# Two graph-attention layers with layer norm, ReLU, masking and residuals

A Trainium2 kernel in raw Bass, and a series of changes to it. Each change is traced through the code, then its result is given.

The kernel runs 64 graphs of 128 nodes through two attention layers as one pipeline of 128 graph passes, with layer 0's rows kept in the DRAM tensor `x1`. Every engine runs the same step sequence over block `n` and position `g`, and in step `4n + g` it works on several graphs at once: normalising graphs four and five ahead, projecting the current block, and scoring, turning and attending graphs five to eight steps behind. The sync queue loads, restacks and stores; Pool makes the normalisation factors, biases, shifts and residual sums; the scalar and vector engines split values into fp16 high and low parts; the tensor engine does the products and transposes. PSUM banks and SBUF buffers are reused by parity or by `k % 4`. Counting semaphores, most with targets computed by the methods of `Slot`, order reuse across engines.

## The inputs

The reference program's inputs, by name, type and shape:

~~~text
x: float32 [64, 128, 384]
adj: float32 [64, 128, 128]
L0_gnn_Wq: float32 [384, 384]
L0_gnn_bq: float32 [384]
L0_gnn_Wk: float32 [384, 384]
L0_gnn_bk: float32 [384]
L0_gnn_Wv: float32 [384, 384]
L0_gnn_bv: float32 [384]
L0_gnn_beta: float32 []
L1_gnn_Wq: float32 [384, 384]
L1_gnn_Wk: float32 [384, 384]
L1_gnn_Wv: float32 [384, 384]
L1_gnn_bv: float32 [384]
L1_gnn_Wo: float32 [384, 384]
L1_gnn_bo: float32 [384]
~~~

## The kernel

This version passes the check below.

~~~python
from contextlib import ExitStack
import numpy as np
import concourse.bass as bass
from concourse import mybir
ALU = mybir.AluOpType
ACT = mybir.ActivationFunctionType
AX_X = mybir.AxisListType.X
F32 = mybir.dt.float32
F16 = mybir.dt.float16
P = 128
HEADS = 12
HD = 32
D = HEADS * HD
KT = D // P
GRAPHS = 64
BG = 4
BLOCKS = GRAPHS // BG
TOK = BG * P
UNIT = 4
UNITS = HEADS // UNIT
FIRST, LAST = range(0, UNITS - 1), range(UNITS - 1, UNITS)
ROWS = P // HD
VW = HD + 1
EPS = 1e-5
WSCALE = 16.0
PSCALE = 1024.0
MASKED = -(2.0**55)
LOWEST = -3.0e38
SCALES = [HD**-0.5 / WSCALE**2, D**-0.5 / WSCALE**2]
BOTH = 2 * BLOCKS
ATTEND = BG + 2
W_Q, W_K, W_V, W_O = range(4)
DMA = 16
class Slot:
    def __init__(self, i, c):
        self.i, self.c = i, c
    def nth(self, k, per=1, offset=0):
        return self.i * (2 * BG * per) + (per * (BG * self.c + k) + offset)
    def block(self, ahead, per=1, offset=0):
        return self.i * (2 * per) + (per * (self.c + ahead) + offset)
    def loaded(self, ahead):
        return (self.i + (self.c + ahead) // 2 + 1) * DMA
    def parity(self, ahead):
        return (self.c + ahead) % 2
def some(value):
    return not isinstance(value, int) or value > 0
def two_layers(nc, x, adj, weights, q_bias, k_bias, v_bias, beta, v1_bias, o_bias, out):
    x1 = nc.dram_tensor("x1", (GRAPHS, P, D), F32, kind="Internal").ap()
    rows_in = [x, x1]
    rows_out = [x1, out]
    with ExitStack() as ctx:
        def sb(name, shape, dt=F32):
            return ctx.enter_context(nc.sbuf_tensor(name, shape, dt))
        def sem(name):
            return ctx.enter_context(nc.semaphore(name))
        def bank(name):
            return ctx.enter_context(nc.psum_tensor(name, [P, 512], F32))
        ident = sb("ident", [P, P])
        w16 = sb("w16", [P, len(weights), 2, KT, D], F16)
        qk_bias = sb("qk_bias", [P, 2, KT])
        v_row = sb("v_row", [P, D])
        res_row = sb("res_row", [P, 2, D])
        beta_col = sb("beta_col", [P, 1])
        half_neg = sb("half_neg", [P, 1])
        xin = sb("xin", [P, 2, BG, D])
        xres = sb("xres", [P, 2, BG, D])
        stats = sb("stats", [P, 2, 6])
        mean_var = sb("mean_var", [P, 2, 2])
        var_eps = sb("var_eps", [P, 2])
        rstd = sb("rstd", [P, 2])
        neg_mean = sb("neg_mean", [P, 2])
        h_rows = sb("h_rows", [P, 2, D])
        hT = sb("hT", [P, 2, 2, KT, TOK], F16)
        qk16 = sb("qk16", [P, 2, 2, KT, TOK], F16)
        stack = sb("stack", [P, 2, 2, HEADS, TOK], F16)
        vals = sb("vals", [P, 2, BG, 2, HEADS, VW], F16)
        vals32 = sb("vals32", [P, 2, D])
        adj_in = sb("adj_in", [P, 2, BG, P])
        bias = sb("bias", [P, 2, BG, P])
        scores = sb("scores", [P, 2, HEADS, P])
        top = sb("top", [P, 4, HEADS])
        probsT = sb("probsT", [P, 2, 2, HEADS, P], F16)
        recip = sb("recip", [P, HEADS])
        zero_top = sb("zero_top", [P, HEADS])
        attn = sb("attn", [P, 2, D])
        attnT = sb("attnT", [P, 2, KT, P], F16)
        y = sb("y", [P, 4, D])
        ps_s = [bank("ps_s0"), bank("ps_s1")]
        ps_t = [bank("ps_t0"), bank("ps_t1")]
        ps_qk = bank("ps_qk")
        ps_v = bank("ps_v")
        ps_o = bank("ps_o")
        ps_turn = bank("ps_turn")
        s_w = [sem(f"s_w{n}") for n in range(3)]
        s_w_hi = sem("s_w_hi")
        s_w_lo = sem("s_w_lo")
        s_small = sem("s_small")
        s_consts = sem("s_consts")
        s_ones = sem("s_ones")
        s_qk_bias = sem("s_qk_bias")
        s_x = [sem(f"s_x{n}") for n in range(2 * BG)]
        s_stats = sem("s_stats")
        s_mean = sem("s_mean")
        s_ln = sem("s_ln")
        s_rstd = sem("s_rstd")
        s_h = sem("s_h")
        s_hT = sem("s_hT")
        s_hT_hi = sem("s_hT_hi")
        s_hT_lo = sem("s_hT_lo")
        s_xres = sem("s_xres")
        s_qk = sem("s_qk")
        s_qk_hi = sem("s_qk_hi")
        s_qk_lo = sem("s_qk_lo")
        s_stack = [[sem(f"s_stack{w}{n}") for n in range(2)] for w in range(2)]
        s_v = sem("s_v")
        s_vals = sem("s_vals")
        s_v_hi = sem("s_v_hi")
        s_v_lo = sem("s_v_lo")
        s_adj = [sem("s_adj0"), sem("s_adj1")]
        s_bias_part = sem("s_bias_part")
        s_bias = sem("s_bias")
        s_s = sem("s_s")
        s_top = sem("s_top")
        s_t = sem("s_t")
        s_probs_hi = sem("s_probs_hi")
        s_probs_lo = sem("s_probs_lo")
        s_shift = sem("s_shift")
        s_exp = sem("s_exp")
        s_o = sem("s_o")
        s_recip = sem("s_recip")
        s_sum = sem("s_sum")
        s_y = sem("s_y")
        s_guard = sem("s_guard")
        s_keep = sem("s_keep")
        s_attn = sem("s_attn")
        s_aT = sem("s_aT")
        s_aT_hi = sem("s_aT_hi")
        s_aT_lo = sem("s_aT_lo")
        s_last = sem("s_last")
        s_out = sem("s_out")
        s_store = [sem(f"s_store{n}") for n in range(4)]
        def weight(layer, which, part, kt):
            return w16[:, 3 * layer + which, part, kt, :]
        w_stages = [rows.rearrange("p a b -> p (a b)")[:, 0:KT * D]
                    for rows in (scores[:, 0, :, :], scores[:, 1, :, :], xres[:, 1, :, :])]
        w_at = [0, 1, 2, 0, 1, 0, 1]
        w_before = [0, 0, 0, 1, 2, 4, 5]
        def layer_of(n, k):
            return (BG * n + k) // GRAPHS if 0 <= BG * n + k < 2 * GRAPHS else None
        def two_qk_banks(n, g):
            return n == 0 or n == 1 and g < ATTEND + 1 - BG
        def qk_bank(n, g, j):
            return ps_o if j == 1 and two_qk_banks(n, g) else ps_qk
        def weights_of_step(n, g):
            if n == -1:
                return range(g, g + 1) if g < 3 else range(0)
            return range(3 + g, 4 + g) if n == 0 else range(0)
        def program(eng, step):
            def slot(s, n):
                for g in range(BG):
                    step(s, n, g)
            slot(Slot(-1, 1), -1)
            for n in range(4):
                slot(Slot(n // 2, n % 2), n)
            with eng.Fori(2, BLOCKS // 2 - 1) as i:
                for c in range(2):
                    slot(Slot(i, c), 4 + c)
            for n in range(BLOCKS - 2, BLOCKS + 4):
                slot(Slot(n // 2, n % 2), n)
            with eng.Fori(BLOCKS // 2 + 2, BLOCKS - 1) as i:
                for c in range(2):
                    slot(Slot(i, c), BLOCKS + 4 + c)
            for n in range(BOTH - 2, BOTH + 2):
                slot(Slot(n // 2, n % 2), n)
        half = TOK // 2
        whole, former, latter = slice(0, TOK), slice(0, half), slice(half, TOK)
        pieces = [((0, whole), (1, former)), ((2, whole), (1, latter)),
                  ((3, whole), (4, former)), ((5, whole), (4, latter))]
        stacked = 4 * ROWS * DMA
        block = ctx.enter_context(nc.Block())
        @block.sync
        def _(sp):
            def value(v):
                return v if isinstance(v, int) else sp.snap(v)
            def load_x(s, n, k):
                q, r = divmod(k, BG)
                layer = layer_of(n, k)
                at = value(s.nth(k, 1, -GRAPHS * layer))
                freed = value(s.nth(k - 2 * BG + 1))
                if layer == 1:
                    stored = value(s.nth(k - r - GRAPHS, DMA // 4, DMA))
                if some(freed):
                    sp.wait_ge(s_xres, freed)
                    sp.nop(nofuse=True)
                    sp.wait_ge(s_h, freed)
                    sp.nop(nofuse=True)
                if layer == 1:
                    sp.wait_ge(s_store[r], stored)
                    sp.nop(nofuse=True)
                sp.dma_start(xin[:, s.parity(q), r, :], rows_in[layer][at]).then_inc(s_x[BG * s.parity(q) + r], DMA)
            def load_adj(s, n, ahead):
                at = value(s.block(ahead, BG, -GRAPHS * layer_of(n + ahead, 0)))
                freed = value(s.nth(BG * (ahead - 1)))
                if some(freed):
                    sp.wait_ge(s_bias, freed)
                    sp.nop(nofuse=True)
                sp.dma_start(adj_in[:, s.parity(ahead), :, :],
                             adj[bass.ds(at, BG)].rearrange("g n m -> n g m")) \
                    .then_inc(s_adj[s.parity(ahead)], DMA)
            def stack_heads(s, which, ahead):
                split = value(s.nth(BG * ahead + BG // 2 * (which + 1), 2))
                freed = value(s.block(ahead - 1, UNITS * BG))
                sp.wait_ge(s_qk_lo, split)
                sp.nop(nofuse=True)
                if some(freed):
                    sp.wait_ge(s_s, freed)
                    sp.nop(nofuse=True)
                for r in range(4):
                    part = r // 2 if which == 0 else r % 2
                    for j in range(ROWS):
                        sp.dma_start(
                            stack[HD * r:HD * (r + 1), s.parity(ahead), which].rearrange(
                                "d (m j) t -> d m j t", j=ROWS)[:, :, j, :],
                            qk16[HD * j:HD * (j + 1), which, part, :, :]) \
                            .then_inc(s_stack[which][s.parity(ahead)], DMA)
            def load_weight(n):
                if w_before[n] > 0:
                    sp.wait_ge(s_w_lo, w_before[n])
                sp.dma_start(w_stages[w_at[n]].rearrange("p (t n) -> p t n", t=KT),
                             weights[n].rearrange("(t p) n -> p t n", p=P)).then_inc(s_w[w_at[n]], DMA)
            start = Slot(0, 0)
            load_x(start, 0, 0)
            load_weight(0)
            for k in range(1, BG):
                load_x(start, 0, k)
            load_weight(1)
            load_weight(2)
            sp.dma_start(beta_col[:, :], beta.unsqueeze(0).to_broadcast([P, 1])).then_inc(s_small, DMA)
            with nc.allow_non_contiguous_dma(reason="384 biases, once"):
                for n, b in enumerate((q_bias, k_bias)):
                    sp.dma_start(qk_bias[:, n, :], b.rearrange("(m p) -> p m", p=P)).then_inc(s_small, DMA)
            for dst, src in ((v_row[:, :], v1_bias), (res_row[:, 0, :], v_bias), (res_row[:, 1, :], o_bias)):
                sp.dma_start(dst, src.unsqueeze(0).to_broadcast([P, D])).then_inc(s_small, DMA)
            load_adj(start, 0, 0)
            for k in range(BG, 2 * BG):
                load_x(start, 0, k)
            load_adj(start, 0, 1)
            load_weight(3)
            load_weight(4)
            def step(s, n, g):
                if n < 0:
                    return
                if n == 0 and g in (1, 2):
                    load_weight(4 + g)
                if g == 0 and 0 < n <= BOTH:
                    stack_heads(s, 1, -1)
                if g == 2 and n < BOTH:
                    stack_heads(s, 0, 0)
                k = g - 1 + 2 * BG
                if layer_of(n, k) is not None and BG * n + k >= 2 * BG:
                    load_x(s, n, k)
                if g == 0 and 1 <= n < BOTH - 1:
                    load_adj(s, n, 1)
                k = g - ATTEND - 2
                if layer_of(n, k) is not None:
                    layer = layer_of(n, k)
                    at = value(s.nth(k, 1, -GRAPHS * layer))
                    summed = value(s.nth(k + 1))
                    sp.wait_ge(s_sum, summed)
                    sp.nop(nofuse=True)
                    sp.dma_start(rows_out[layer][at], y[:, k % 4, :]).then_inc(s_store[k % 4], DMA)
            program(sp, step)
            for n in range(4):
                sp.wait_ge(s_store[n], DMA * 2 * GRAPHS // 4)
                sp.nop(nofuse=True)
        @block.gpsimd
        def _(pool):
            nc.gpsimd.memset(ident[:, :], 1.0).then_inc(s_consts, 1)
            nc.gpsimd.memset(half_neg[:, :], -0.5).then_inc(s_consts, 1)
            pool.wait_ge(s_consts, 2)
            nc.gpsimd.affine_select(out=ident[:, :], in_=ident[:, :], compare_op=ALU.is_equal, fill=0.0,
                                    base=0, pattern=[[1, P]], channel_multiplier=-1).then_inc(s_consts, 1)
            def normaliser(s, k):
                b = k % 2
                pool.wait_ge(s_mean, s.nth(k + 1))
                if some(s.nth(k - 1)):
                    pool.wait_ge(s_h, s.nth(k - 1))
                pool.nop(nofuse=True)
                nc.gpsimd.tensor_scalar(var_eps[:, b:b + 1], mean_var[:, b, 1:2], EPS, 1.0, ALU.add, ALU.mult) \
                    .then_inc(s_ln, 1)
                pool.wait_ge(s_ln, s.nth(k, 2, 1))
                nc.gpsimd.tensor_tensor(rstd[:, b:b + 1], var_eps[:, b:b + 1], half_neg[:, :], ALU.pow) \
                    .then_inc(s_ln, 1)
                pool.wait_ge(s_ln, s.nth(k, 2, 2))
                pool.nop(nofuse=True)
                nc.gpsimd.tensor_scalar(neg_mean[:, b:b + 1], mean_var[:, b, 0:1], rstd[:, b:b + 1], -1.0,
                                        ALU.mult, ALU.mult).then_inc(s_rstd, 1)
            def make_bias(s, layer, g):
                b = s.parity(0)
                if g == 0:
                    pool.wait_ge(s_adj[b], s.loaded(0))
                if some(s.nth(g + 1 - 2 * BG)):
                    pool.wait_ge(s_top, s.nth(g + 1 - 2 * BG, UNITS))
                pool.nop(nofuse=True)
                a, o = adj_in[:, b, g], bias[:, b, g]
                if layer == 0:
                    nc.gpsimd.tensor_scalar(o, a, 0.0, MASKED, ALU.is_le, ALU.mult).then_inc(s_bias_part, 1)
                    nc.gpsimd.tensor_scalar(a, a, beta_col[:, 0:1], 0.0, ALU.mult, ALU.add).then_inc(s_bias_part, 1)
                    pool.wait_ge(s_bias_part, s.nth(g + 1, 2))
                    nc.gpsimd.tensor_tensor(o, o, a, ALU.add).then_inc(s_bias, 1)
                else:
                    nc.gpsimd.tensor_scalar(o, a, 2.0 / SCALES[1], 0.0, ALU.mult, ALU.add).then_inc(s_bias, 1)
            def residual(s, n, k):
                q, r = divmod(k, BG)
                pool.wait_ge(s_x[BG * s.parity(q) + r], s.loaded(q))
                if some(s.nth(k - 2 * BG + 1)):
                    pool.wait_ge(s_sum, s.nth(k - 2 * BG + 1))
                nc.gpsimd.tensor_tensor(xres[:, s.parity(q), r, :], xin[:, s.parity(q), r, :],
                                        res_row[:, layer_of(n, k), :], ALU.add).then_inc(s_xres, 1)
            normaliser(Slot(0, 0), 0)
            def scale_beta():
                pool.wait_ge(s_small, 6 * DMA)
                nc.gpsimd.tensor_scalar(beta_col[:, :], beta_col[:, :], 1.0 / SCALES[0], 0.0, ALU.mult, ALU.add) \
                    .then_inc(s_consts, 1)
                pool.wait_ge(s_consts, 4)
            def shift(s, k, units):
                pool.wait_ge(s_top, s.nth(k, UNITS, units.stop))
                heads = slice(UNIT * units.start, UNIT * units.stop)
                t = scores[:, k % 2, heads]
                nc.gpsimd.tensor_tensor(
                    t, t, top[:, k % 4, heads].unsqueeze(2).to_broadcast([P, heads.stop - heads.start, P]),
                    ALU.subtract).then_inc(s_shift, 1)
            def add_residual(s, n, k):
                q, r = divmod(k, BG)
                if layer_of(n, k) == 0:
                    pool.wait_ge(s_y, s.nth(k + 1))
                else:
                    pool.wait_ge(s_out, s.nth(k - GRAPHS + 1))
                nc.gpsimd.tensor_tensor(y[:, k % 4, :], y[:, k % 4, :], xres[:, s.parity(q), r, :], ALU.add) \
                    .then_inc(s_sum, 1)
            def step(s, n, g):
                if n == 0 and g == 0:
                    scale_beta()
                attends = layer_of(n, g - ATTEND) is not None
                if attends:
                    shift(s, g - ATTEND, FIRST)
                if layer_of(n, g - ATTEND - 2) == 0:
                    add_residual(s, n, g - ATTEND - 2)
                if layer_of(n, g + BG + 1) is not None:
                    normaliser(s, g + BG + 1)
                if attends:
                    shift(s, g - ATTEND, LAST)
                if n == 1 and g == 1:
                    pool.wait_ge(s_w_lo, 3)
                if layer_of(n, g - 1) is not None:
                    residual(s, n, g - 1)
                if 0 <= n < BOTH:
                    make_bias(s, layer_of(n, 0), g)
                if layer_of(n, g - ATTEND - 2) == 1:
                    add_residual(s, n, g - ATTEND - 2)
                if 0 <= n < BOTH:
                    if layer_of(n, 0) == 1:
                        pool.wait_ge(s_v_hi, s.nth(g + 1))
                        nc.gpsimd.tensor_tensor(vals[:, s.parity(0), g, 1, :, 0:HD],
                                                vals32[:, g % 2, :].rearrange("p (h d) -> p h d", h=HEADS),
                                                vals[:, s.parity(0), g, 0, :, 0:HD], ALU.subtract) \
                            .then_inc(s_v_lo, 1)
            program(pool, step)
        @block.scalar
        def _(act):
            def weight_high(n):
                act.wait_ge(s_w[w_at[n]], DMA * w_at[:n + 1].count(w_at[n]))
                nc.scalar.activation(w16[:, n, 0, :, :].rearrange("p t n -> p (t n)"), w_stages[w_at[n]], ACT.Copy,
                                     scale=WSCALE).then_inc(s_w_hi, 1)
            def probs_high(s, k, u):
                act.wait_ge(s_t, s.nth(k, UNITS, u + 1))
                if u == 0 and some(s.nth(k - 1)):
                    act.wait_ge(s_o, s.nth(k - 1))
                nc.scalar.activation(
                    probsT[:, k % 2, 0, UNIT * u:UNIT * (u + 1), :].rearrange("p h k -> p (h k)"),
                    ps_t[(UNITS * k + u) % 2][:, :], ACT.Copy, scale=PSCALE).then_inc(s_probs_hi, 1)
            def exponentials(s, k, units):
                part = 1 if units is FIRST else 2
                act.wait_ge(s_shift, s.nth(k, 2, part))
                t = scores[:, k % 2, UNIT * units.start:UNIT * units.stop]
                nc.scalar.activation(t, t, ACT.Exp).then_inc(s_exp, 1)
            def qk_high(s, n, g, j):
                tile, tokens = pieces[g][j]
                which, m = divmod(tile, KT)
                act.wait_ge(s_qk, s.nth(g, 2, j + 1))
                if m == 0 and some(s.block(0)):
                    act.wait_ge(s_stack[which][s.parity(-1)], s.loaded(-1) * (stacked // DMA))
                dst, src = qk16[:, which, 0, m, tokens], qk_bank(n, g, j)[:, tokens]
                if layer_of(n, 0) == 0:
                    nc.scalar.activation(dst, src, ACT.Identity, bias=qk_bias[:, which, m:m + 1]) \
                        .then_inc(s_qk_hi, 1)
                else:
                    nc.scalar.activation(dst, src, ACT.Copy).then_inc(s_qk_hi, 1)
            def step(s, n, g):
                if n == 0 and g == 0:
                    act.wait_ge(s_qk_bias, 2)
                projects = 0 <= n < BOTH
                now, lagged, late = (layer_of(n, g - ATTEND - lag) for lag in range(3))
                k = g + BG
                if layer_of(n, k) is not None:
                    q, r = divmod(k, BG)
                    act.wait_ge(s_rstd, s.nth(k + 1))
                    if some(s.nth(k - 1)):
                        act.wait_ge(s_hT, s.nth(k - 1))
                    b = k % 2
                    nc.scalar.activation(h_rows[:, b, :], xin[:, s.parity(q), r, :], ACT.Identity,
                                         bias=neg_mean[:, b:b + 1], scale=rstd[:, b:b + 1]).then_inc(s_h, 1)
                for m in weights_of_step(n, g):
                    weight_high(m)
                if lagged is not None:
                    for u in FIRST:
                        probs_high(s, g - ATTEND - 1, u)
                if projects:
                    qk_high(s, n, g, 0)
                k = g - ATTEND - 2
                if late == 1:
                    act.wait_ge(s_aT, s.nth(k, 1, 1 - GRAPHS))
                    nc.scalar.activation(attnT[:, 0, :, :],
                                         ps_turn[:, 0:D].rearrange("p (t k) -> p t k", t=KT), ACT.Copy) \
                        .then_inc(s_aT_hi, 1)
                if lagged is not None:
                    for u in LAST:
                        probs_high(s, g - ATTEND - 1, u)
                if now is not None:
                    exponentials(s, g - ATTEND, FIRST)
                if projects:
                    layer = layer_of(n, 0)
                    act.wait_ge(s_vals if layer else s_v, s.nth(g + 1))
                    if layer_of(n, g - 2 * BG) is not None:
                        act.wait_ge(s_o, s.nth(g - 2 * BG + 1))
                    src = vals32[:, g % 2, :] if layer else ps_v[:, 0:D]
                    nc.scalar.activation(vals[:, s.parity(0), g, 0, :, 0:HD],
                                         src.rearrange("p (h d) -> p h d", h=HEADS), ACT.Copy).then_inc(s_v_hi, 1)
                k = g - ATTEND - 2
                if late == 1:
                    act.wait_ge(s_last, s.nth(k - GRAPHS + 1))
                    act.wait_ge(s_store[k % 4], s.nth(k - k % 4, DMA // 4))
                    nc.scalar.activation(y[:, k % 4, :], ps_o[:, 0:D], ACT.Copy, scale=1.0 / WSCALE).then_inc(s_out, 1)
                k = g + BG
                if layer_of(n, k) is not None:
                    q, r = divmod(k, BG)
                    act.wait_ge(s_hT, s.nth(k + 1))
                    if g == 0 and n >= 1:
                        act.wait_ge(s_v, s.nth(0))
                    nc.scalar.activation(hT[:, s.parity(q), 0, :, P * r:P * (r + 1)],
                                         ps_turn[:, 0:D].rearrange("p (t k) -> p t k", t=KT), ACT.Relu) \
                        .then_inc(s_hT_hi, 1)
                if projects:
                    qk_high(s, n, g, 1)
                if now is not None:
                    exponentials(s, g - ATTEND, LAST)
            program(act, step)
        @block.vector
        def _(dve):
            def weight_low(n):
                dve.wait_ge(s_w_hi, n + 1)
                nc.vector.scalar_tensor_tensor(w16[:, n, 1, :, :].rearrange("p t n -> p (t n)"), w_stages[w_at[n]],
                                               WSCALE, w16[:, n, 0, :, :].rearrange("p t n -> p (t n)"),
                                               ALU.mult, ALU.subtract).then_inc(s_w_lo, 1)
            def statistics(s, k):
                q, r = divmod(k, BG)
                b = k % 2
                dve.wait_ge(s_x[BG * s.parity(q) + r], s.loaded(q))
                if some(s.nth(k - 1)):
                    dve.wait_ge(s_rstd, s.nth(k - 1))
                nc.vector.bn_stats(stats[:, b, :], xin[:, s.parity(q), r, :]).then_inc(s_stats, 1)
            def aggregate(s, k):
                b = k % 2
                dve.wait_ge(s_stats, s.nth(k + 1))
                dve.nop(nofuse=True)
                nc.vector.bn_aggr(mean_var[:, b, :], stats[:, b, :]).then_inc(s_mean, 1)
            def scores_and_tops(s, n, k, units):
                q, r = divmod(k, BG)
                if units is FIRST:
                    dve.wait_ge(s_bias, s.nth(k + 1))
                    if some(s.nth(k - 1)):
                        dve.wait_ge(s_t, s.nth(k - 1, UNITS))
                for u in units:
                    dve.wait_ge(s_s, s.nth(k, UNITS, u + 1))
                    dve.nop(nofuse=True)
                    for j in range(UNIT):
                        h = UNIT * u + j
                        ins = nc.vector.tensor_tensor_reduce(
                            scores[:, k % 2, h, :], ps_s[(UNITS * k + u) % 2][:, P * j:P * (j + 1)],
                            bias[:, s.parity(q), r, :], SCALES[layer_of(n, k)], LOWEST, ALU.add, ALU.max,
                            top[:, k % 4, h:h + 1])
                    ins.then_inc(s_top, 1)
            def probs_low(s, k, u):
                dve.wait_ge(s_probs_hi, s.nth(k, UNITS, u + 1))
                lo, hi = (probsT[:, k % 2, part, UNIT * u:UNIT * (u + 1), :].rearrange("p h k -> p (h k)")
                          for part in (1, 0))
                nc.vector.scalar_tensor_tensor(lo, ps_t[(UNITS * k + u) % 2][:, :], PSCALE, hi,
                                               ALU.mult, ALU.subtract).then_inc(s_probs_lo, 1)
            def qk_low(s, n, g, j):
                tile, tokens = pieces[g][j]
                which, m = divmod(tile, KT)
                dve.wait_ge(s_qk_hi, s.nth(g, 2, j + 1))
                dst, hi, src = qk16[:, which, 1, m, tokens], qk16[:, which, 0, m, tokens], qk_bank(n, g, j)[:, tokens]
                if layer_of(n, 0) == 0:
                    nc.vector.scalar_tensor_tensor(dst, src, qk_bias[:, which, m:m + 1], hi,
                                                   ALU.add, ALU.subtract).then_inc(s_qk_lo, 1)
                else:
                    nc.vector.tensor_tensor(dst, src, hi, ALU.subtract).then_inc(s_qk_lo, 1)
            def values(s, n, g):
                def heads(rows):
                    return rows.rearrange("p (h d) -> p h d", h=HEADS)
                if layer_of(n, 0) == 0:
                    dve.wait_ge(s_v_hi, s.nth(g + 1))
                    nc.vector.tensor_tensor(vals[:, s.parity(0), g, 1, :, 0:HD], heads(ps_v[:, 0:D]),
                                            vals[:, s.parity(0), g, 0, :, 0:HD], ALU.subtract).then_inc(s_vals, 1)
                else:
                    dve.wait_ge(s_v, s.nth(g + 1))
                    if layer_of(n, g - 2) == 1:
                        dve.wait_ge(s_v_lo, s.nth(g - 1, 1, -GRAPHS))
                    nc.vector.tensor_tensor(vals32[:, g % 2, :], ps_v[:, 0:D], v_row[:, :], ALU.add).then_inc(s_vals, 1)
            def normalise(s, n, k):
                layer = layer_of(n, k)
                dve.wait_ge(s_o, s.nth(k + 1))
                o = ps_o[:, 0:HEADS * VW].rearrange("p (h d) -> p h d", h=HEADS)
                sums = o[:, :, HD]
                nc.vector.reciprocal(recip[:, :], sums).then_inc(s_recip, 1)
                if layer == 1:
                    nc.vector.scalar_tensor_tensor(zero_top[:, :], top[:, k % 4, :], 0.0, sums,
                                                   ALU.is_equal, ALU.mult).then_inc(s_guard, 1)
                    dve.wait_ge(s_recip, s.nth(k + 1))
                    dve.wait_ge(s_guard, s.nth(k - GRAPHS + 1))
                    nc.vector.scalar_tensor_tensor(recip[:, :], zero_top[:, :], WSCALE * PSCALE * P, recip[:, :],
                                                   ALU.not_equal, ALU.mult).then_inc(s_keep, 1)
                    dve.wait_ge(s_keep, s.nth(k - GRAPHS + 1))
                    if layer_of(n, k - 2) == 1:
                        dve.wait_ge(s_aT, s.nth(k - GRAPHS - 1))
                    dst, ready = attn[:, k % 2, :], s_attn
                else:
                    dve.wait_ge(s_recip, s.nth(k + 1))
                    if layer_of(n, k - 4) == 0:
                        dve.wait_ge(s_store[k % 4], s.nth(k - k % 4, DMA // 4))
                    dst, ready = y[:, k % 4, :], s_y
                nc.vector.tensor_tensor(dst.rearrange("p (h d) -> p h d", h=HEADS), o[:, :, 0:HD],
                                        recip[:, :].unsqueeze(2).to_broadcast([P, HEADS, HD]), ALU.mult) \
                    .then_inc(ready, 1)
            for part, one in enumerate((WSCALE, 0.0)):
                for n in range(2):
                    nc.vector.memset(vals[:, n, :, part, :, HD:VW], one).then_inc(s_ones, 1)
            statistics(Slot(0, 0), 0)
            aggregate(Slot(0, 0), 0)
            def scale_biases():
                dve.wait_ge(s_small, 6 * DMA)
                for b in (qk_bias[:, :, :], v_row[:, :]):
                    nc.vector.tensor_scalar(b, b, WSCALE, None, ALU.mult).then_inc(s_qk_bias, 1)
                dve.wait_ge(s_qk_bias, 2)
                dve.wait_ge(s_ones, 4)
            def step(s, n, g):
                if n == 0 and g == 0:
                    scale_biases()
                projects = 0 <= n < BOTH
                now, lagged, late = (layer_of(n, g - ATTEND - lag) for lag in range(3))
                if late is not None:
                    normalise(s, n, g - ATTEND - 2)
                if lagged is not None:
                    for u in FIRST:
                        probs_low(s, g - ATTEND - 1, u)
                if layer_of(n, g + BG + 1) is not None:
                    statistics(s, g + BG + 1)
                if projects:
                    qk_low(s, n, g, 0)
                if layer_of(n, g + BG + 1) is not None:
                    aggregate(s, g + BG + 1)
                k = g - ATTEND - 2
                if late == 1:
                    dve.wait_ge(s_aT_hi, s.nth(k - GRAPHS + 1))
                    nc.vector.tensor_tensor(attnT[:, 1, :, :],
                                            ps_turn[:, 0:D].rearrange("p (t k) -> p t k", t=KT),
                                            attnT[:, 0, :, :], ALU.subtract).then_inc(s_aT_lo, 1)
                if now is not None:
                    scores_and_tops(s, n, g - ATTEND, LAST)
                if projects and layer_of(n, 0) == 1:
                    values(s, n, g)
                if lagged is not None:
                    for u in LAST:
                        probs_low(s, g - ATTEND - 1, u)
                if projects and layer_of(n, 0) == 0:
                    values(s, n, g)
                for m in weights_of_step(n, g):
                    weight_low(m)
                k = g + BG
                if layer_of(n, k) is not None:
                    q, r = divmod(k, BG)
                    dve.wait_ge(s_hT_hi, s.nth(k + 1))
                    nc.vector.scalar_tensor_tensor(hT[:, s.parity(q), 1, :, P * r:P * (r + 1)],
                                                   ps_turn[:, 0:D].rearrange("p (t k) -> p t k", t=KT), 0.0,
                                                   hT[:, s.parity(q), 0, :, P * r:P * (r + 1)],
                                                   ALU.max, ALU.subtract).then_inc(s_hT_lo, 1)
                if projects:
                    qk_low(s, n, g, 1)
                if layer_of(n, g - ATTEND + 1) is not None:
                    scores_and_tops(s, n, g - ATTEND + 1, FIRST)
            program(dve, step)
        @block.tensor
        def _(pe):
            pe.wait_ge(s_consts, 3)
            def turn(rows):
                for t in range(KT):
                    ins = nc.tensor.transpose(ps_turn[:, P * t:P * (t + 1)], rows[:, P * t:P * (t + 1)], ident[:, :])
                return ins
            def split_product(dst, stationary, moving):
                for t in range(KT):
                    for n, (a, b) in enumerate(((0, 0), (0, 1), (1, 0))):
                        ins = nc.tensor.matmul(dst, stationary(a, t), moving(b, t),
                                               start=(t == 0 and n == 0), stop=(t == KT - 1 and n == 2))
                return ins
            def score_unit(s, k, u):
                q, r = divmod(k, BG)
                if u == 0 and r == 0:
                    for which in range(2):
                        pe.wait_ge(s_stack[which][s.parity(q)], s.loaded(q) * (stacked // DMA))
                if some(s.nth(k, UNITS, u - 1)):
                    pe.wait_ge(s_top, s.nth(k, UNITS, u - 1))
                for j in range(UNIT):
                    h = UNIT * u + j
                    ins = nc.tensor.matmul(ps_s[(UNITS * k + u) % 2][:, P * j:P * (j + 1)],
                                           stack[:, s.parity(q), 0, h, P * r:P * (r + 1)],
                                           stack[:, s.parity(q), 1, h, P * r:P * (r + 1)],
                                           start=True, stop=True)
                ins.then_inc(s_s, 1)
            def turn_unit(s, k, u):
                if u == FIRST.start:
                    pe.wait_ge(s_exp, s.nth(k, 2, 1))
                if u == LAST.start:
                    pe.wait_ge(s_exp, s.nth(k, 2, 2))
                if some(s.nth(k, UNITS, u - 1)):
                    pe.wait_ge(s_probs_lo, s.nth(k, UNITS, u - 1))
                for j in range(UNIT):
                    ins = nc.tensor.transpose(ps_t[(UNITS * k + u) % 2][:, P * j:P * (j + 1)],
                                              scores[:, k % 2, UNIT * u + j, :], ident[:, :])
                ins.then_inc(s_t, 1)
            def attend(s, n, k):
                q, r = divmod(k, BG)
                pe.wait_ge(s_probs_lo, s.nth(k, UNITS, UNITS))
                if layer_of(n, k) == 1:
                    pe.wait_ge(s_v_lo, s.nth(k - GRAPHS + 1))
                if layer_of(n, k - 1) == 0:
                    pe.wait_ge(s_y, s.nth(k))
                elif layer_of(n, k - 1) == 1:
                    pe.wait_ge(s_out, s.nth(k - GRAPHS))
                for h in range(HEADS):
                    for m, (a, b) in enumerate(((0, 0), (0, 1), (1, 0))):
                        ins = nc.tensor.matmul(ps_o[:, VW * h:VW * (h + 1)], probsT[:, k % 2, a, h, :],
                                               vals[:, s.parity(q), r, b, h, :], start=(m == 0), stop=(m == 2))
                ins.then_inc(s_o, 1)
            def project(s, n, g, j):
                tile, tokens = pieces[g][j]
                which, m = divmod(tile, KT)
                if g == 0 and j == 0:
                    pe.wait_ge(s_hT_lo, s.nth(BG))
                before = s.nth(g, 2, j - 1 if two_qk_banks(n, g) else j)
                if some(before):
                    pe.wait_ge(s_qk_lo, before)
                b = s.parity(0)
                split_product(qk_bank(n, g, j)[:, tokens],
                              lambda a, kt: weight(layer_of(n, 0), which, a, kt)[:, P * m:P * (m + 1)],
                              lambda a, kt: hT[:, b, a, kt, tokens]).then_inc(s_qk, 1)
            def project_values(s, n, g):
                if some(s.nth(g)):
                    pe.wait_ge(s_vals, s.nth(g))
                b = s.parity(0)
                split_product(ps_v[:, 0:D], lambda a, kt: hT[:, b, a, kt, P * g:P * (g + 1)],
                              lambda a, kt: weight(layer_of(n, 0), W_V, a, kt)).then_inc(s_v, 1)
            def step(s, n, g):
                projects = 0 <= n < BOTH
                k = g - ATTEND
                now, lagged, late = (layer_of(n, k - lag) for lag in range(3))
                if n == 0 and g == 0:
                    pe.wait_ge(s_w_lo, 3)
                if n == BLOCKS and g == 0:
                    pe.wait_ge(s_w_lo, len(weights))
                if lagged is not None:
                    for u in FIRST:
                        turn_unit(s, k - 1, u)
                if projects:
                    project(s, n, g, 0)
                if late == 1:
                    pe.wait_ge(s_attn, s.nth(k - 1 - GRAPHS))
                    if layer_of(n, g + BG - 1) is not None:
                        pe.wait_ge(s_hT_lo, s.nth(g + BG))
                    elif layer_of(n, k - 3) == 1:
                        pe.wait_ge(s_aT_lo, s.nth(k - 2 - GRAPHS))
                    turn(attn[:, k % 2, :]).then_inc(s_aT, 1)
                if now is not None:
                    for u in LAST:
                        score_unit(s, k, u)
                if lagged is not None:
                    for u in LAST:
                        turn_unit(s, k - 1, u)
                if projects:
                    project_values(s, n, g)
                if late == 1:
                    pe.wait_ge(s_aT_lo, s.nth(k - 1 - GRAPHS))
                    split_product(ps_o[:, 0:D], lambda a, kt: attnT[:, a, kt, :],
                                  lambda a, kt: weight(1, W_O, a, kt)).then_inc(s_last, 1)
                if layer_of(n, g + BG) is not None:
                    pe.wait_ge(s_h, s.nth(g + BG + 1))
                    if some(s.nth(g + BG)):
                        pe.wait_ge(s_hT_lo, s.nth(g + BG))
                    if late == 1:
                        pe.wait_ge(s_aT_lo, s.nth(k - 1 - GRAPHS))
                    turn(h_rows[:, g % 2, :]).then_inc(s_hT, 1)
                if projects:
                    project(s, n, g, 1)
                if layer_of(n, k + 1) is not None:
                    for u in FIRST:
                        score_unit(s, k + 1, u)
                if lagged is not None:
                    attend(s, n, k - 1)
            program(pe, step)
_WEIGHTS = ['L0_gnn_Wq', 'L0_gnn_Wk', 'L0_gnn_Wv', 'L1_gnn_Wq', 'L1_gnn_Wk', 'L1_gnn_Wv', 'L1_gnn_Wo']
_INS = ['x', 'adj', 'L0_gnn_bq', 'L0_gnn_bk', 'L0_gnn_bv', 'L0_gnn_beta', 'L1_gnn_bv', 'L1_gnn_bo']
def kernel(**inputs):
    import concourse.bacc as _bacc
    from concourse.bass_utils import run_bass_kernel_spmd as _run
    nc = _bacc.Bacc("TRN2", target_bir_lowering=False, num_devices=1)
    arrays, args = {}, {}
    for name in _INS + _WEIGHTS:
        a = np.asarray(inputs[name])
        if name.startswith('L1_gnn_W'):
            a = a.T
        a = np.ascontiguousarray(a.reshape((1,)) if a.ndim == 0 else a)
        arrays[f"in_{name}_dram"] = a
        args[name] = nc.dram_tensor(f"in_{name}_dram", a.shape, mybir.dt.from_np(a.dtype), kind="ExternalInput").ap()
    out = nc.dram_tensor("out_0_dram", (GRAPHS, P, D), F32, kind="ExternalOutput").ap()
    two_layers(nc, args['x'], args['adj'], [args[n] for n in _WEIGHTS], args['L0_gnn_bq'], args['L0_gnn_bk'],
               args['L0_gnn_bv'], args['L0_gnn_beta'], args['L1_gnn_bv'], args['L1_gnn_bo'], out)
    r = _run(nc, [arrays], core_ids=[0])
    return r.results[0]["out_0_dram"]
~~~

## The check

Each version is built for the chip and then run in the instruction-level simulator with its race detector on. The run must end, and the outputs must be finite and agree with the reference within bounds. A version can fail by a data race (a PSUM bank conflict among them), a semaphore race, a deadlock, NaN or inf, wrong values, a read of memory that it has not written, or a refusal by the build. The simulator fills memory that was never written with NaN and refuses most reads of bytes that still belong to an earlier tile.

## Change 1, to the kernel above

~~~diff
--- before.py
+++ after.py
@@ -548,19 +548,16 @@
                     nc.vector.memset(vals[:, n, :, part, :, HD:VW], one).then_inc(s_ones, 1)
             statistics(Slot(0, 0), 0)
             aggregate(Slot(0, 0), 0)
-            def scale_biases():
-                dve.wait_ge(s_small, 6 * DMA)
-                for b in (qk_bias[:, :, :], v_row[:, :]):
-                    nc.vector.tensor_scalar(b, b, WSCALE, None, ALU.mult).then_inc(s_qk_bias, 1)
-                dve.wait_ge(s_qk_bias, 2)
-                dve.wait_ge(s_ones, 4)
+            dve.wait_ge(s_small, 6 * DMA)
+            for b in (qk_bias[:, :, :], v_row[:, :]):
+                nc.vector.tensor_scalar(b, b, WSCALE, None, ALU.mult).then_inc(s_qk_bias, 1)
+            dve.wait_ge(s_qk_bias, 2)
+            dve.wait_ge(s_ones, 4)
             def step(s, n, g):
-                if n == 0 and g == 0:
-                    scale_biases()
                 projects = 0 <= n < BOTH
                 now, lagged, late = (layer_of(n, g - ATTEND - lag) for lag in range(3))
-                if late is not None:
-                    normalise(s, n, g - ATTEND - 2)
+                if now is not None:
+                    scores_and_tops(s, n, g - ATTEND, FIRST)
                 if lagged is not None:
                     for u in FIRST:
                         probs_low(s, g - ATTEND - 1, u)
@@ -585,8 +582,6 @@
                         probs_low(s, g - ATTEND - 1, u)
                 if projects and layer_of(n, 0) == 0:
                     values(s, n, g)
-                for m in weights_of_step(n, g):
-                    weight_low(m)
                 k = g + BG
                 if layer_of(n, k) is not None:
                     q, r = divmod(k, BG)
@@ -597,8 +592,10 @@
                                                    ALU.max, ALU.subtract).then_inc(s_hT_lo, 1)
                 if projects:
                     qk_low(s, n, g, 1)
-                if layer_of(n, g - ATTEND + 1) is not None:
-                    scores_and_tops(s, n, g - ATTEND + 1, FIRST)
+                if lagged is not None:
+                    normalise(s, n, g - ATTEND - 1)
+                for m in weights_of_step(n, g):
+                    weight_low(m)
             program(dve, step)
         @block.tensor
         def _(pe):
~~~

On the vector queue the change hoists the bias scaling ahead of the step program, opens each step with FIRST `scores_and_tops`, and ends it with `normalise` of the lagged graph and `weight_low`. Two things are to be checked: whether `attend` can raise `s_o` without needing any vector instruction behind the waiting `normalise`, and whether FIRST `score_unit` needs no `s_top` count from the `scores_and_tops` it feeds.

Let G be graph `4n + g - 7`. The moved `normalise` waits for `s_o` at G+1, and the tensor step ends with `attend` for the same G. `attend` waits for `s_probs_lo` at 3G+3, raised by three `probs_low` calls earlier in this vector step, and for `s_y` at G, raised by the `normalise` that closed the previous step. In layer 1, `s_v_lo` comes from Pool seven steps earlier, and `s_out` follows `s_last`, which needs `s_attn` from the previous step and `s_aT_lo` from earlier in this one. Nothing behind the waiting `normalise` is needed.

Ahead of `attend` stands FIRST `score_unit` for graph G+2, waiting for `s_top` at 3G+5 and 3G+6. Graph G+1's LAST `scores_and_tops`, in the middle of the vector step, raises 3G+6; G+2's own counts begin at 3G+7. The two units fill different `ps_s` banks, so the tensor queue proceeds to `attend`.

The hoisted wait for `s_small` at 96 is met by six loads issued before the sync queue's first wait.

Verdict: it passes the check.

Result: the version passed the check.

## Change 2, on top of change 1

~~~diff
--- before.py
+++ after.py
@@ -147,10 +147,6 @@
         w_before = [0, 0, 0, 1, 2, 4, 5]
         def layer_of(n, k):
             return (BG * n + k) // GRAPHS if 0 <= BG * n + k < 2 * GRAPHS else None
-        def two_qk_banks(n, g):
-            return n == 0 or n == 1 and g < ATTEND + 1 - BG
-        def qk_bank(n, g, j):
-            return ps_o if j == 1 and two_qk_banks(n, g) else ps_qk
         def weights_of_step(n, g):
             if n == -1:
                 return range(g, g + 1) if g < 3 else range(0)
@@ -318,11 +314,10 @@
                 nc.gpsimd.tensor_tensor(xres[:, s.parity(q), r, :], xin[:, s.parity(q), r, :],
                                         res_row[:, layer_of(n, k), :], ALU.add).then_inc(s_xres, 1)
             normaliser(Slot(0, 0), 0)
-            def scale_beta():
-                pool.wait_ge(s_small, 6 * DMA)
-                nc.gpsimd.tensor_scalar(beta_col[:, :], beta_col[:, :], 1.0 / SCALES[0], 0.0, ALU.mult, ALU.add) \
-                    .then_inc(s_consts, 1)
-                pool.wait_ge(s_consts, 4)
+            pool.wait_ge(s_small, 6 * DMA)
+            nc.gpsimd.tensor_scalar(beta_col[:, :], beta_col[:, :], 1.0 / SCALES[0], 0.0, ALU.mult, ALU.add) \
+                .then_inc(s_consts, 1)
+            pool.wait_ge(s_consts, 4)
             def shift(s, k, units):
                 pool.wait_ge(s_top, s.nth(k, UNITS, units.stop))
                 heads = slice(UNIT * units.start, UNIT * units.stop)
@@ -339,8 +334,6 @@
                 nc.gpsimd.tensor_tensor(y[:, k % 4, :], y[:, k % 4, :], xres[:, s.parity(q), r, :], ALU.add) \
                     .then_inc(s_sum, 1)
             def step(s, n, g):
-                if n == 0 and g == 0:
-                    scale_beta()
                 attends = layer_of(n, g - ATTEND) is not None
                 if attends:
                     shift(s, g - ATTEND, FIRST)
@@ -390,15 +383,14 @@
                 act.wait_ge(s_qk, s.nth(g, 2, j + 1))
                 if m == 0 and some(s.block(0)):
                     act.wait_ge(s_stack[which][s.parity(-1)], s.loaded(-1) * (stacked // DMA))
-                dst, src = qk16[:, which, 0, m, tokens], qk_bank(n, g, j)[:, tokens]
+                dst, src = qk16[:, which, 0, m, tokens], ps_qk[:, tokens]
                 if layer_of(n, 0) == 0:
                     nc.scalar.activation(dst, src, ACT.Identity, bias=qk_bias[:, which, m:m + 1]) \
                         .then_inc(s_qk_hi, 1)
                 else:
                     nc.scalar.activation(dst, src, ACT.Copy).then_inc(s_qk_hi, 1)
+            act.wait_ge(s_qk_bias, 2)
             def step(s, n, g):
-                if n == 0 and g == 0:
-                    act.wait_ge(s_qk_bias, 2)
                 projects = 0 <= n < BOTH
                 now, lagged, late = (layer_of(n, g - ATTEND - lag) for lag in range(3))
                 k = g + BG
@@ -410,8 +402,6 @@
                     b = k % 2
                     nc.scalar.activation(h_rows[:, b, :], xin[:, s.parity(q), r, :], ACT.Identity,
                                          bias=neg_mean[:, b:b + 1], scale=rstd[:, b:b + 1]).then_inc(s_h, 1)
-                for m in weights_of_step(n, g):
-                    weight_high(m)
                 if lagged is not None:
                     for u in FIRST:
                         probs_high(s, g - ATTEND - 1, u)
@@ -454,6 +444,8 @@
                     qk_high(s, n, g, 1)
                 if now is not None:
                     exponentials(s, g - ATTEND, LAST)
+                for m in weights_of_step(n, g):
+                    weight_high(m)
             program(act, step)
         @block.vector
         def _(dve):
@@ -500,7 +492,7 @@
                 tile, tokens = pieces[g][j]
                 which, m = divmod(tile, KT)
                 dve.wait_ge(s_qk_hi, s.nth(g, 2, j + 1))
-                dst, hi, src = qk16[:, which, 1, m, tokens], qk16[:, which, 0, m, tokens], qk_bank(n, g, j)[:, tokens]
+                dst, hi, src = qk16[:, which, 1, m, tokens], qk16[:, which, 0, m, tokens], ps_qk[:, tokens]
                 if layer_of(n, 0) == 0:
                     nc.vector.scalar_tensor_tensor(dst, src, qk_bias[:, which, m:m + 1], hi,
                                                    ALU.add, ALU.subtract).then_inc(s_qk_lo, 1)
@@ -558,6 +550,8 @@
                 now, lagged, late = (layer_of(n, g - ATTEND - lag) for lag in range(3))
                 if now is not None:
                     scores_and_tops(s, n, g - ATTEND, FIRST)
+                if late is not None:
+                    normalise(s, n, g - ATTEND - 2)
                 if lagged is not None:
                     for u in FIRST:
                         probs_low(s, g - ATTEND - 1, u)
@@ -592,8 +586,6 @@
                                                    ALU.max, ALU.subtract).then_inc(s_hT_lo, 1)
                 if projects:
                     qk_low(s, n, g, 1)
-                if lagged is not None:
-                    normalise(s, n, g - ATTEND - 1)
                 for m in weights_of_step(n, g):
                     weight_low(m)
             program(dve, step)
@@ -654,11 +646,10 @@
                 which, m = divmod(tile, KT)
                 if g == 0 and j == 0:
                     pe.wait_ge(s_hT_lo, s.nth(BG))
-                before = s.nth(g, 2, j - 1 if two_qk_banks(n, g) else j)
-                if some(before):
-                    pe.wait_ge(s_qk_lo, before)
+                if some(s.nth(g, 2, j)):
+                    pe.wait_ge(s_qk_lo, s.nth(g, 2, j))
                 b = s.parity(0)
-                split_product(qk_bank(n, g, j)[:, tokens],
+                split_product(ps_qk[:, tokens],
                               lambda a, kt: weight(layer_of(n, 0), which, a, kt)[:, P * m:P * (m + 1)],
                               lambda a, kt: hT[:, b, a, kt, tokens]).then_inc(s_qk, 1)
             def project_values(s, n, g):
@@ -675,6 +666,9 @@
                     pe.wait_ge(s_w_lo, 3)
                 if n == BLOCKS and g == 0:
                     pe.wait_ge(s_w_lo, len(weights))
+                if now is not None:
+                    for u in FIRST:
+                        score_unit(s, k, u)
                 if lagged is not None:
                     for u in FIRST:
                         turn_unit(s, k - 1, u)
@@ -708,9 +702,6 @@
                     turn(h_rows[:, g % 2, :]).then_inc(s_hT, 1)
                 if projects:
                     project(s, n, g, 1)
-                if layer_of(n, k + 1) is not None:
-                    for u in FIRST:
-                        score_unit(s, k + 1, u)
                 if lagged is not None:
                     attend(s, n, k - 1)
             program(pe, step)
~~~

The change puts every query and key projection in `ps_qk`, hoists the `beta_col` scaling and `s_qk_bias` wait, and moves `weight_high`, `normalise` and FIRST `score_unit` in their queues. Two things are to be checked: whether `project` waits on `s_qk_lo` for every reader of the `ps_qk` columns it overwrites, and whether `score_unit`, `normalise` and `attend` wait on `s_top`, `s_o` and `s_y` without a cycle.

Write t for `4n + g`. A projection waits for `s.nth(g, 2, j)`, which is 2t+j, the number of projections before it. Each `qk_low` adds one to `s_qk_lo` after waiting for `s_qk_hi`, so the count covers the scalar and the vector read of `ps_qk`, for whole and half columns alike. With `j` of 1 the last increment is `qk_low(s, n, g, 0)` of the same step, and what precedes it on the vector queue needs nothing from the second `project`.

The tensor step opens with FIRST `score_unit` for graph t-6. It needs `s_top` up to 3(t-6), completed by graph t-7's LAST tops in the previous vector step. The vector step opens with the matching `scores_and_tops`, then runs `normalise` for t-8, waiting for `s_o` at t-7 from the `attend` that closed the previous tensor step. This step's `attend`, for t-7, waits for `s_y` at t-7 from that `normalise`, or in layer 1 for `s_out`, which follows its `s_attn`. Each of these waits points to an earlier position, so no circle forms.

Verdict: it passes the check.

Result: the version passed the check.

## Change 3, on top of change 2

~~~diff
--- before.py
+++ after.py
@@ -264,10 +264,10 @@
                     summed = value(s.nth(k + 1))
                     sp.wait_ge(s_sum, summed)
                     sp.nop(nofuse=True)
-                    sp.dma_start(rows_out[layer][at], y[:, k % 4, :]).then_inc(s_store[k % 4], DMA)
+                    sp.dma_start(rows_out[layer][at], y[:, k % 2, :]).then_inc(s_store[k % 2], DMA)
             program(sp, step)
-            for n in range(4):
-                sp.wait_ge(s_store[n], DMA * 2 * GRAPHS // 4)
+            for n in range(2):
+                sp.wait_ge(s_store[n], DMA * GRAPHS)
                 sp.nop(nofuse=True)
         @block.gpsimd
         def _(pool):
~~~

The sync queue's output store now reads `y[:, k % 2, :]` and increments `s_store[k % 2]`, and the final loop waits for two semaphores at `DMA * GRAPHS`. Two things are to be checked: whether the stored row of `y` is the one that `add_residual` completed for that graph, and whether every `s_store` wait in `load_x`, `normalise` and the scalar `step` is reached by the right stores.

In layer 0 `normalise` writes `y[:, k % 4, :]` and `add_residual` adds `xres` into the same row. Graph 2 is finished in row 2, while its store now reads row 0, still graph 0's finished result. So `x1` receives graph 0's row in place of graph 2's.

`s_store[0]` now counts graphs 0, 2, 4 and so on: graph 0's store brings it to 16 and graph 2's to 32. `normalise` for graph 4 overwrites row 0 after waiting for `s.nth(k - k % 4, DMA // 4)`, which is 4 × 4 = 16. Graph 0's store alone satisfies that. Graph 2's store, issued once `s_sum` reached 3, reads the same row with no completion wait between. Later loads on that queue do not help: before this write the vector queue has waited on `s_x` only up to graph 16's load, issued in step 9, and graph 2's store is issued in step 10. The vector write races with the store's read of `y`.

`normalise` for graph 6 would also wait for `s_store[2]` at 16, which nothing increments now. Graph 4 precedes it on the vector queue, so the race is met first.

Verdict: it fails with a data race.

Result: the version failed with a data race.

~~~text
RaceCondition: Single-core race (core 0)
WRITE(y) without proper synchronization with prior op READ(y) that updates s_store0 to 32, but this WRITE only waited on s_store0 >= 16. The prior op is SDMA packets on HWDGE queue of SP (qSPDynamicHW) engines 0,1,2,3,4,5,6,7,8,9,10,11,12,13,14,15 (#117 on engine 0).
Prior Instruction I-235 :  SP DMACopy out=[dt.float32@x1_set+98304:[[384, 128], [1, 384]]] in=[dt.float32@y_set:[[1536, 128], [1, 384]]] queue=qSPDynamicHW mode=Copy oob_is_err=True cce_op=AluOpType.bypass single_packet=False ant_dge_precooked=True  update:S[s_store0]+=16
Current Instruction I-5815 : DVE TensorTensor wait:S[s_store0]>=16 out=[dt.float32@y_set:[[1536, 128], [1, 384]]] in=[dt.float32@ps_o_set:[[512, 128], [33, 12], [1, 32]], dt.float32@recip_set:[[12, 128], [1, 12], [0, 32]]] op=AluOpType.mult  update:S[s_y]++1
~~~

## Change 4, on top of change 2

~~~diff
--- before.py
+++ after.py
@@ -191,7 +191,7 @@
                     sp.wait_ge(s_h, freed)
                     sp.nop(nofuse=True)
                 if layer == 1:
-                    sp.wait_ge(s_store[r], stored)
+                    sp.wait_ge(s_store[r % 2], stored)
                     sp.nop(nofuse=True)
                 sp.dma_start(xin[:, s.parity(q), r, :], rows_in[layer][at]).then_inc(s_x[BG * s.parity(q) + r], DMA)
             def load_adj(s, n, ahead):
~~~

For second-layer loads, `load_x` now waits on `s_store[r % 2]` instead of `s_store[r]`, with the count `stored` unchanged. Two things are to be checked: whether each load with `r` of 2 or 3 is ordered after the completed store of the `x1` row it reads, and whether `s_store[0]` and `s_store[1]` reach `stored` without needing work queued behind that wait.

Let the `x1` row be A = 4m+r, so `stored` is 16(m+1). For `r` of 2 or 3 the changed wait covers row A-2's store, not row A's. Graph A+4 reuses the same row of `y`. Before writing it, `normalise`, or the scalar `step` when A is 60 or more, waits for `s_store[k % 4]` at 16(m+1), the full count through row A's store. That write leads through `s_y` or `s_out` to `add_residual`, and so to the sync queue's own wait for `s_sum` at A+5 in step A+12. The load of row A stands in step A+57 of the same queue. For A = 2 the `s_sum` wait is in step 14 and the load in step 59, so the row has landed.

`s_store[0]` gets its increment number m+1 from row 4m, stored in step 4m+8; the load with `r` of 2 stands in step 4m+59. For `s_store[1]` the steps are 4m+9 and 4m+60. Both stores are already issued when the wait is reached, so it needs only transfers in flight and nothing queued behind it.

Verdict: it passes the check.

Result: the version passed the check.
